# A change to a kernel

A Trainium2 kernel in raw Bass. Each change is traced through the code before it is run; then its result is given, and at the end why.

## The inputs

From the reference program:

~~~python
kernel_name = 'mk_dlrm_tower_d1_rec_r8_6b107f'
~~~

The reference program's inputs, by name, type and shape:

~~~text
r_dense_features: float32 [512, 128]
ids: int32 [512, 26]
tbl_0: float32 [125000, 128]
tbl_1: float32 [12500, 128]
tbl_2: float32 [1000, 128]
tbl_3: float32 [12500, 128]
tbl_4: float32 [1000, 128]
tbl_5: float32 [1250, 128]
tbl_6: float32 [1000, 128]
tbl_7: float32 [12500, 128]
tbl_8: float32 [1250, 128]
tbl_9: float32 [1250, 128]
tbl_10: float32 [12500, 128]
tbl_11: float32 [1250, 128]
tbl_12: float32 [1250, 128]
tbl_13: float32 [1000, 128]
tbl_14: float32 [1000, 128]
tbl_15: float32 [1250, 128]
tbl_16: float32 [1250, 128]
tbl_17: float32 [1000, 128]
tbl_18: float32 [1000, 128]
tbl_19: float32 [12500, 128]
tbl_20: float32 [1250, 128]
tbl_21: float32 [12500, 128]
tbl_22: float32 [12500, 128]
tbl_23: float32 [1000, 128]
tbl_24: float32 [1000, 128]
tbl_25: float32 [1250, 128]
W_top1: float32 [607, 512]
b_top1: float32 [512]
W_top2: float32 [512, 256]
b_top2: float32 [256]
W_top3: float32 [256, 1]
~~~

## The kernel

This version passes the check below.

~~~python
from contextlib import ExitStack
import numpy as np
import concourse.bass as bass
from concourse import mybir
F32 = mybir.dt.float32
F32R = mybir.dt.float32r
I32 = mybir.dt.int32
I16 = mybir.dt.int16
ALU = mybir.AluOpType
ACT = mybir.ActivationFunctionType
P = 128
BATCH, DIM, FIELDS = 512, 128, 26
TILES = BATCH // P
SLOTS = FIELDS + 1
HALF = (SLOTS - 1) // 2
ETS = SLOTS + 1
H1, H2 = 512, 256
ONEHOT = [2, 4, 6, 13, 14, 17, 18, 23, 24, 5, 8, 9, 11]
CHUNKS = [8, 8, 8, 8, 8, 8, 8, 8, 8, 10, 10, 10, 10]
NOH = len(ONEHOT)
CH_MAX = max(CHUNKS)
ROW_COLS = CH_MAX
GATHERED = [f for f in range(FIELDS) if f not in ONEHOT]
GROUP = [2, 4, 4, 3]
GROUPS = len(GROUP)
GROUP_AT = [sum(GROUP[:i]) for i in range(GROUPS + 1)]
DENSE_SLOT = 1
SET_SLOT = [0, 2, 4, 6, 8, 10, 12]
GROUP_SLOT = [14, 16, 20, 24]
assert GROUP_AT[-1] == len(GATHERED) and SLOTS % 2 == 1
RAWS = 3
SETS = [[0], [1, 2], [3, 4], [5, 6], [7, 8], [9, 10], [11, 12]]
SET_COUNT = len(SETS)
def unit_columns(u):
    n = [CHUNKS[j] for j in SETS[u // 2]]
    half, rest = min(n) // 2, (min(n) + max(n)) // 2
    cs = [*range(half), *range(min(n), rest)] if u % 2 == 0 else [*range(half, min(n)), *range(rest, max(n))]
    return [(c, s) for c in cs for s in range(len(n)) if c < n[s]]
UNITS = 2 * SET_COUNT
COLS = [unit_columns(u) for u in range(UNITS)]
COLS_MAX = max(len(q) for q in COLS)
MARKS = [[(c, [x for x, _ in q].index(c), [s for x, s in q if x == c][0], [x for x, _ in q].count(c))
          for c in sorted({x for x, _ in q})] for q in COLS]
TURN_BANKS = 3
PAUSES = (41, 43)
PARTS = 8
ACT_MARKS = [0, 0, 1, 1, 1, 1, 0, 1, 1, 1, 1, 1, 1, 1]
ACT_AT = [3, 3, 3, 3, 3, 3, 3, 3, 3, 3, 4, 4, 4, 4]
def by_act(u, m):
    return ACT_AT[u] <= m < ACT_AT[u] + ACT_MARKS[u]
DVE_MARKS = [len(MARKS[u]) - ACT_MARKS[u] for u in range(UNITS)]
NEAR = SLOTS - HALF
ZCH = 3
ZF = SLOTS // ZCH
ZK = ZF * HALF
AHEAD = ZF + HALF
BLK = 32
QUADS = P // BLK
NT1, NT2 = H1 // P, H2 // P
FROM = [0, 2 * P, 3 * P]
SIZE = [2 * P, P, P]
PLACE = [0, 0, P]
BLOCKS = len(SIZE)
def slot_fields():
    at = {DENSE_SLOT: 0}
    for slot, fields in zip(SET_SLOT, SETS):
        at.update({slot + s: 1 + ONEHOT[j] for s, j in enumerate(fields)})
    at.update({GROUP_SLOT[i] + k: 1 + GATHERED[GROUP_AT[i] + k] for i in range(GROUPS) for k in range(GROUP[i])})
    return [at[slot] for slot in range(SLOTS)]
def w1_pair_rows():
    of = slot_fields()
    rows = []
    for f in range(SLOTS):
        for step in range(1, HALF + 1):
            a, b = sorted((of[f], of[(f + step) % SLOTS]))
            if a == 0:
                rows.append(DIM + b - 1)
            else:
                i, j = a - 1, b - 1
                rows.append(DIM + FIELDS + i * FIELDS - i * (i + 1) // 2 + j - i - 1)
    return rows
def dlrm_tower(nc, ids, ids_oh, dense_t, oh_tables, tables, w1_pairs, w1_dense, w2, w3, b1, b2, ident, rows, out):
    ctx = ExitStack()
    with ctx:
        def sb(name, shape, dt=F32):
            return ctx.enter_context(nc.sbuf_tensor(name, shape, dt))
        def psum(name, shape):
            return ctx.enter_context(nc.psum_tensor(name, shape, F32))
        def sem(name):
            return ctx.enter_context(nc.semaphore(name))
        ids_sb = sb("ids_sb", [P, TILES * FIELDS], I32)
        ids_bc = sb("ids_bc", [P, NOH, BATCH], I16)
        ident_sb = sb("ident_sb", [P, P])
        rows_sb = sb("rows_sb", [P, 2 * ROW_COLS + 1])
        raw = sb("raw", [P, RAWS, COLS_MAX * DIM])
        hi = sb("hi", [P, 2, COLS_MAX * DIM], F32R)
        lo = sb("lo", [P, 2, COLS_MAX * DIM], F32R)
        onehot = sb("onehot", [P, 2, COLS_MAX * BATCH], F32R)
        dist = sb("dist", [P, 2 * BATCH])
        vecs = sb("vecs", [P, BATCH, ETS])
        dense = sb("dense", [P, BATCH])
        got = sb("got", [P, TILES, len(GATHERED), DIM])
        zfull = sb("zfull", [P, SLOTS + HALF, BLK])
        pairs = sb("pairs", [P, SLOTS, HALF])
        zt = sb("zt", [ZK, ZCH, 2 * P])
        w1p_sb = sb("w1p_sb", [ZK, ZCH, H1])
        w1d_sb = sb("w1d_sb", [P, 2, H1])
        w2_sb = sb("w2_sb", [P, NT1, H2])
        w3_sb = sb("w3_sb", [P, NT2])
        b1_sb = sb("b1_sb", [P, NT1])
        b2_sb = sb("b2_sb", [P, NT2])
        h1 = sb("h1", [P, NT1, 2 * P])
        h2 = dist[:].rearrange("p (m b) -> p m b", m=NT2)
        y_sb = sb("y_sb", [P, TILES])
        turn_ps = [psum(f"turn_ps{i}", [P, 512]) for i in range(TURN_BANKS)]
        gram_banks = psum("gram_ps", [P, 2, 512])
        gram_ps = gram_banks[:].rearrange("p s (b g) -> p (s b) g", g=BLK)
        zt_ps = psum("zt_ps", [P, 512])
        h1_banks = psum("h1_ps", [P, 2, 512])
        h1_ps = [h1_banks[:, i, :] for i in range(2)]
        set_banks = [h1_banks, gram_banks]
        banks_of = [h1_ps, h1_ps, turn_ps[1:3]]
        h1_at = [[banks_of[g][n // 2][:, n % 2 * SIZE[g]:(n % 2 + 1) * SIZE[g]] for n in range(NT1)] for g in range(BLOCKS)]
        h2_at = [[banks_of[g][m][:, 0:SIZE[g]] for m in range(NT2)] for g in range(BLOCKS)]
        y_ps = zt_ps[:, ZCH * P:ZCH * P + TILES]
        zt0_ps = turn_ps[0][0:ZK, 0:P]
        blank = sem("blank")
        ids_in = sem("ids_in")
        rows_in = sem("rows_in")
        bc_in = [sem(f"bc_in{k}") for k in range(SET_COUNT)]
        table_in = [sem(f"table_in{u}") for u in range(UNITS)]
        table0_in = sem("table0_in")
        ident_in = sem("ident_in")
        dense_in = sem("dense_in")
        weights_in = sem("weights_in")
        dense_moved = sem("dense_moved")
        gathered = [[sem(f"gathered{t}_{i}") for i in range(GROUPS)] for t in range(TILES)]
        hi_ready = sem("hi_ready")
        lo_ready = sem("lo_ready")
        oh_dve = sem("oh_dve")
        dist_ready = sem("dist_ready")
        oh_act = sem("oh_act")
        looked_up = sem("looked_up")
        fixed_ready = sem("fixed_ready")
        turned = sem("turned")
        vecs_moved = sem("vecs_moved")
        gram_done = sem("gram_done")
        z_ready = sem("z_ready")
        near_ready = sem("near_ready")
        pairs_ready = sem("pairs_ready")
        zt_done = sem("zt_done")
        zt_ready = sem("zt_ready")
        zt0_ready = sem("zt0_ready")
        w1_summed = sem("w1_summed")
        h1_done = sem("h1_done")
        h1a_ready = sem("h1a_ready")
        h1b_ready = sem("h1b_ready")
        h2_done = sem("h2_done")
        h2_ready = sem("h2_ready")
        h2_far_ready = sem("h2_far_ready")
        y_done = sem("y_done")
        y_ready = sem("y_ready")
        out_done = sem("out_done")
        def walk(f0, f1):
            z = zfull[:]
            return bass.AP(z.tensor, z.offset + BLK + (BLK + 1) * f0, [z.ap[0], [BLK + 1, f1 - f0], [BLK, HALF]])
        def width(u):
            return len(COLS[u]) * DIM
        def dve_marks(u, m):
            return sum(DVE_MARKS[:u]) + sum(not by_act(u, i) for i in range(m))
        def act_marks(u, m):
            return sum(ACT_MARKS[:u]) + sum(by_act(u, i) for i in range(m))
        def mark_of(u, q):
            return [c for c, _, _, _ in MARKS[u]].index(COLS[u][q][0])
        def columns(u, m):
            c, q, s, n = MARKS[u][m]
            j = SETS[u // 2][s]
            there = onehot[:, u % 2, q * BATCH:(q + n) * BATCH].rearrange("p (n b) -> p n b", n=n)
            return there, ids_bc[:, j:j + n, :]
        block = ctx.enter_context(nc.Block())
        @block.sync
        def _(sp):
            sp.dma_start(ids_bc[:, 0:len(SETS[0]), :], ids_oh[0:len(SETS[0])].rearrange("(o j) b -> o j b", o=1).to_broadcast(
                [P, len(SETS[0]), BATCH])).then_inc(bc_in[0], 16)
            sp.dma_start(ids_sb[:], ids).then_inc(ids_in, 16)
            for u in range(1, UNITS):
                if u >= RAWS:
                    sp.wait_ge(lo_ready, u - RAWS + 1)
                sp.dma_start(raw[:, u % RAWS, 0:width(u)], oh_tables[u]).then_inc(table_in[u], 16)
                if u == 1:
                    sp.dma_start(ident_sb[:], ident).then_inc(ident_in, 16)
                if u % 2 == 1 and u < UNITS - 1:
                    k = u // 2 + 1
                    j, n = SETS[k][0], len(SETS[k])
                    sp.dma_start(ids_bc[:, j:j + n, :], ids_oh[j:j + n].rearrange("(o j) b -> o j b", o=1).to_broadcast(
                        [P, n, BATCH])).then_inc(bc_in[k], 16)
            sp.dma_start(dense[:], dense_t).then_inc(dense_in, 16)
            for there, here in ((w1p_sb, w1_pairs), (w1d_sb, w1_dense), (w2_sb, w2), (w3_sb, w3), (b1_sb, b1), (b2_sb, b2)):
                sp.dma_start(there[:], here).then_inc(weights_in, 16)
            sp.wait_ge(y_ready, 1)
            sp.dma_start(out, y_sb[:]).then_inc(out_done, 16)
            sp.wait_ge(out_done, 16)
        @block.gpsimd
        def _(pool):
            pool.wait_ge(ids_in, 16)
            for t in range(TILES):
                for i, k in ((i, k) for i in range(GROUPS) for k in range(GROUP_AT[i], GROUP_AT[i + 1])):
                    at = t * FIELDS + GATHERED[k]
                    if t * len(GATHERED) + k in PAUSES:
                        pool.wait_ge(gram_done, PAUSES.index(t * len(GATHERED) + k) + 1)
                    nc.gpsimd.indirect_dma_start(
                        out=got[:, t, k, :], out_offset=None, in_=tables[k],
                        in_offset=bass.IndirectOffsetOnAxis(ap=ids_sb[:, at:at + 1], axis=0),
                    ).then_inc(gathered[t][i], 16)
        @block.scalar
        def _(act):
            half = width(0) // 2
            act.dma_start(rows_sb[:], rows).then_inc(rows_in, 16)
            act.dma_start(raw[:, 0, 0:half], oh_tables[0][:, 0:half]).then_inc(table0_in, 16)
            act.dma_start(raw[:, 0, half:width(0)], oh_tables[0][:, half:]).then_inc(table_in[0], 16)
            def split(u):
                if u >= 2:
                    act.wait_ge(looked_up, u - 1)
                if u == 0:
                    act.wait_ge(table0_in, 16)
                    nc.scalar.activation(hi[:, 0, 0:half], raw[:, 0, 0:half], ACT.Copy).then_inc(hi_ready, 1)
                    act.wait_ge(table_in[0], 16)
                    nc.scalar.activation(hi[:, 0, half:width(0)], raw[:, 0, half:width(0)], ACT.Copy).then_inc(hi_ready, 1)
                else:
                    act.wait_ge(table_in[u], 16)
                    nc.scalar.activation(hi[:, u % 2, 0:width(u)], raw[:, u % RAWS, 0:width(u)], ACT.Copy).then_inc(hi_ready, 1)
            def mark(u):
                act.wait_ge(rows_in, 16)
                act.wait_ge(bc_in[u // 2], 16)
                for m in range(ACT_AT[u], ACT_AT[u] + ACT_MARKS[u]):
                    c, _, _, fields = MARKS[u][m]
                    there, row_numbers = columns(u, m)
                    far = dist[:, 0:fields * BATCH].rearrange("p (n b) -> p n b", n=fields)
                    n = act_marks(u, m)
                    if n > 0:
                        act.wait_ge(oh_act, n)
                    nc.scalar.activation(far, row_numbers, ACT.Square, bias=rows_sb[:, ROW_COLS + c:ROW_COLS + c + 1]
                                         ).then_inc(dist_ready, 1)
                    act.wait_ge(dist_ready, n + 1)
                    nc.scalar.activation(there, far, ACT.Relu, bias=rows_sb[:, 2 * ROW_COLS:], scale=-1.0
                                         ).then_inc(oh_act, 1)
            def move_looked_up(k, b0=0, b1=BATCH):
                act.wait_ge(looked_up, 2 * k + 2)
                at, n = SET_SLOT[k], len(SETS[k])
                nc.scalar.activation(vecs[:, b0:b1, at:at + n], set_banks[k % 2][:, 0:n, b0:b1].rearrange("d s b -> d b s"),
                                     ACT.Copy).then_inc(fixed_ready, 1)
            def move_group(t, i):
                act.wait_ge(turned, GROUPS * t + i + 1)
                nc.scalar.activation(
                    vecs[:, t * P:(t + 1) * P, GROUP_SLOT[i]:GROUP_SLOT[i] + GROUP[i]],
                    turn_ps[(GROUPS * t + i) % TURN_BANKS][:, 0:GROUP[i] * P].rearrange("d (s b) -> d b s", s=GROUP[i]),
                    ACT.Copy).then_inc(vecs_moved, 1)
            def relu_h1a(g):
                act.wait_ge(h1_done, 2 * g + 1)
                for n in range(NT1 // 2):
                    nc.scalar.activation(h1[:, n, PLACE[g]:PLACE[g] + SIZE[g]], h1_at[g][n], ACT.Relu, bias=b1_sb[:, n:n + 1]
                                         ).then_inc(h1a_ready, 1)
            def relu_h2(g):
                act.wait_ge(h2_done, NT2 * g + 1)
                nc.scalar.activation(h2[:, 0, FROM[g]:FROM[g] + SIZE[g]], h2_at[g][0], ACT.Relu, bias=b2_sb[:, 0:1]
                                     ).then_inc(h2_ready, 1)
            def near_pairs(t):
                act.wait_ge(z_ready, 2 * t + 1)
                if t > 0:
                    act.wait_ge(zt_done, t)
                nc.scalar.activation(pairs[:, 0:NEAR, :], walk(0, NEAR), ACT.Copy).then_inc(near_ready, 1)
            split(0)
            mark(0)
            split(1)
            mark(1)
            split(2)
            mark(2)
            move_looked_up(0)
            split(3)
            mark(3)
            move_group(0, 0)
            split(4)
            mark(4)
            move_looked_up(1)
            move_group(0, 1)
            split(5)
            mark(5)
            split(6)
            mark(6)
            move_looked_up(2)
            move_group(0, 2)
            split(7)
            mark(7)
            move_group(0, 3)
            split(8)
            mark(8)
            move_looked_up(3)
            move_group(1, 0)
            split(9)
            mark(9)
            move_group(1, 1)
            split(10)
            mark(10)
            move_looked_up(4)
            move_group(1, 2)
            split(11)
            mark(11)
            split(12)
            mark(12)
            move_looked_up(5)
            move_group(1, 3)
            split(13)
            mark(13)
            move_looked_up(6, 0, P)
            move_looked_up(6, P, BATCH)
            act.wait_ge(weights_in, 6 * 16)
            move_group(2, 0)
            move_group(2, 1)
            near_pairs(0)
            move_group(2, 2)
            near_pairs(1)
            move_group(2, 3)
            relu_h1a(0)
            relu_h2(0)
            move_group(3, 0)
            near_pairs(2)
            move_group(3, 1)
            move_group(3, 2)
            move_group(3, 3)
            relu_h1a(1)
            act.wait_ge(z_ready, 2 * (TILES - 1) + 1)
            act.wait_ge(zt_done, TILES - 1)
            nc.scalar.activation(pairs[:, 0:ZF, :], walk(0, ZF), ACT.Copy).then_inc(near_ready, 1)
            act.wait_ge(z_ready, 2 * (TILES - 1) + 2)
            nc.scalar.activation(pairs[:, ZF:NEAR, :], walk(ZF, NEAR), ACT.Copy).then_inc(near_ready, 1)
            act.wait_ge(zt_done, TILES)
            nc.scalar.activation(zt[:, 0, P:], zt0_ps, ACT.Copy).then_inc(zt0_ready, 1)
            relu_h2(1)
            relu_h1a(2)
            relu_h2(2)
            act.wait_ge(y_done, 1)
            nc.scalar.activation(y_sb[:], y_ps, ACT.Copy).then_inc(y_ready, 1)
        @block.vector
        def _(dve):
            nc.vector.memset(h1[:, 0, :], 0.0).then_inc(blank, 1)
            dve.wait_ge(rows_in, 16)
            for u in range(UNITS):
                if u % 2 == 0:
                    dve.wait_ge(bc_in[u // 2], 16)
                if u >= 2:
                    dve.wait_ge(looked_up, u - 1)
                for m, (c, _, _, _) in enumerate(MARKS[u]):
                    if by_act(u, m):
                        continue
                    there, row_numbers = columns(u, m)
                    nc.vector.tensor_scalar(there, row_numbers, rows_sb[:, c:c + 1], None, ALU.is_equal).then_inc(oh_dve, 1)
                dve.wait_ge(hi_ready, u + 2)
                nc.vector.tensor_tensor(lo[:, u % 2, 0:width(u)], raw[:, u % RAWS, 0:width(u)],
                                        hi[:, u % 2, 0:width(u)], ALU.subtract).then_inc(lo_ready, 1)
            dve.wait_ge(dense_in, 16)
            nc.vector.tensor_copy(vecs[:, :, DENSE_SLOT], dense[:]).then_inc(dense_moved, 1)
            dve.wait_ge(weights_in, 6 * 16)
            nc.vector.tensor_tensor(w1d_sb[:, 0, :], w1d_sb[:, 0, :], w1d_sb[:, 1, :], ALU.add).then_inc(w1_summed, 1)
            def pair_products(t):
                dve.wait_ge(gram_done, t + 1)
                if t > 0:
                    dve.wait_ge(near_ready, t)
                    dve.wait_ge(pairs_ready, t)
                nc.vector.transpose(zfull[:, 0:SLOTS, :], gram_ps[:, :, 0:SLOTS].rearrange("q b g -> q g b")
                                    ).then_inc(z_ready, 1)
                nc.vector.transpose(zfull[:, SLOTS:, :], gram_ps[:, :, 0:HALF].rearrange("q b g -> q g b")
                                    ).then_inc(z_ready, 1)
                dve.wait_ge(z_ready, 2 * t + 2)
                if t > 0:
                    dve.wait_ge(zt_done, t)
                nc.vector.tensor_copy(pairs[:, NEAR:, :], walk(NEAR, SLOTS)).then_inc(pairs_ready, 1)
            def zt_copy(t):
                dve.wait_ge(zt_done, t + 1)
                if t == 2:
                    dve.wait_ge(h1_done, 2)
                at = t % 2 * P
                nc.vector.tensor_copy(zt[:, :, at:at + P], zt_ps[0:ZK, 0:ZCH * P].rearrange("k (c b) -> k c b", c=ZCH)
                                      ).then_inc(zt_ready, 1)
            def relu_h1b(g):
                dve.wait_ge(h1_done, 2 * g + 2)
                for n in range(NT1 // 2, NT1):
                    nc.vector.tensor_scalar(h1[:, n, PLACE[g]:PLACE[g] + SIZE[g]], h1_at[g][n], b1_sb[:, n:n + 1], 0.0,
                                            ALU.add, ALU.max).then_inc(h1b_ready, 1)
            def relu_h2_far(g):
                dve.wait_ge(h2_done, NT2 * g + 2)
                nc.vector.tensor_scalar(h2[:, 1, FROM[g]:FROM[g] + SIZE[g]], h2_at[g][1], b2_sb[:, 1:2], 0.0, ALU.add, ALU.max
                                        ).then_inc(h2_far_ready, 1)
            pair_products(0)
            zt_copy(0)
            pair_products(1)
            zt_copy(1)
            relu_h1b(0)
            relu_h2_far(0)
            pair_products(2)
            zt_copy(2)
            relu_h1b(1)
            dve.wait_ge(gram_done, TILES)
            dve.wait_ge(near_ready, TILES - 1)
            dve.wait_ge(pairs_ready, TILES - 1)
            for row, g0, g1 in ((0, 0, AHEAD), (AHEAD, AHEAD, SLOTS), (SLOTS, 0, HALF)):
                nc.vector.transpose(zfull[:, row:row + g1 - g0, :], gram_ps[:, :, g0:g1].rearrange("q b g -> q g b")
                                    ).then_inc(z_ready, 1)
            dve.wait_ge(z_ready, 2 * (TILES - 1) + 3)
            dve.wait_ge(zt_done, TILES - 1)
            nc.vector.tensor_copy(pairs[:, NEAR:, :], walk(NEAR, SLOTS)).then_inc(pairs_ready, 1)
            dve.wait_ge(zt_done, TILES + 1)
            nc.vector.tensor_copy(zt[:, 1:, P:], zt_ps[0:ZK, P:ZCH * P].rearrange("k (c b) -> k c b", c=ZCH - 1)
                                  ).then_inc(zt_ready, 1)
            relu_h2_far(1)
            relu_h1b(2)
            relu_h2_far(2)
        @block.tensor
        def _(pe):
            def look_up(u):
                banks = set_banks[u // 2 % 2]
                if u >= 4 and u % 2 == 0:
                    pe.wait_ge(fixed_ready, u // 2 - 1)
                for q, (c, s) in enumerate(COLS[u]):
                    m = mark_of(u, q)
                    if by_act(u, m):
                        pe.wait_ge(oh_act, act_marks(u, m) + 1)
                    else:
                        pe.wait_ge(oh_dve, dve_marks(u, m) + 1)
                    if q == 0:
                        pe.wait_ge(hi_ready, u + 2 if u > 0 else 1)
                    if u == 0 and q == len(COLS[0]) // 2:
                        pe.wait_ge(hi_ready, 2)
                    nc.tensor.matmul(banks[:, s, :], hi[:, u % 2, q * DIM:(q + 1) * DIM],
                                     onehot[:, u % 2, q * BATCH:(q + 1) * BATCH], start=(c == 0), stop=False)
                pe.wait_ge(lo_ready, u + 1)
                for q, (c, s) in enumerate(COLS[u]):
                    last = nc.tensor.matmul(banks[:, s, :], lo[:, u % 2, q * DIM:(q + 1) * DIM],
                                            onehot[:, u % 2, q * BATCH:(q + 1) * BATCH], start=False,
                                            stop=(c == CHUNKS[SETS[u // 2][s]] - 1))
                last.then_inc(looked_up, 1)
            def keep_busy(bank, moved):
                pe.wait_ge(vecs_moved, moved)
                nc.tensor.matmul(turn_ps[bank][:, 0:H2], ident_sb[:], w2_sb[:, 0, :], start=True, stop=True)
            def turn_group(t, i):
                n = GROUPS * t + i
                pe.wait_ge(gathered[t][i], 16 * GROUP[i])
                if n >= TURN_BANKS:
                    pe.wait_ge(vecs_moved, n + 1 - TURN_BANKS)
                for k in range(GROUP[i]):
                    last = nc.tensor.transpose(turn_ps[n % TURN_BANKS][:, k * P:(k + 1) * P], got[:, t, GROUP_AT[i] + k, :],
                                               ident_sb[:])
                last.then_inc(turned, 1)
            def gram(t, part=0, parts=1):
                if part == 0:
                    pe.wait_ge(vecs_moved, GROUPS * t + GROUPS)
                    if t > 0:
                        pe.wait_ge(z_ready, 2 * t)
                for b in range(BLK * part // parts, BLK * (part + 1) // parts):
                    for j in range(QUADS):
                        v = vecs[:, t * P + BLK * j + b, 0:SLOTS]
                        last = nc.tensor.matmul(gram_ps[BLK * j:BLK * j + SLOTS, b, 0:SLOTS], v, v,
                                                start=True, stop=True)
                if part == parts - 1:
                    last.then_inc(gram_done, 1)
            def turn_pairs(t, c0=0):
                pe.wait_ge(near_ready, t + 1 if c0 == 0 else t + 2)
                for c in range(c0, ZCH):
                    if ZF * (c + 1) > NEAR >= ZF * c:
                        pe.wait_ge(pairs_ready, t + 1)
                    last = nc.tensor.transpose(zt_ps[0:ZK, c * P:(c + 1) * P],
                                               pairs[:, ZF * c:ZF * (c + 1), :].rearrange("b f s -> b (f s)"),
                                               ident_sb[:])
                last.then_inc(zt_done, 1)
            def layer1_dense(g, parts=range(NT1)):
                for n in parts:
                    nc.tensor.matmul(h1_at[g][n], w1d_sb[:, 0, n * P:(n + 1) * P], dense[:, FROM[g]:FROM[g] + SIZE[g]],
                                     start=(n % 2 == 0), stop=False, skip_group_check=True)
            def layer1_pairs_of_tile(t, parts=range(NT1)):
                pe.wait_ge(zt_ready, t + 1)
                for n in parts:
                    for c in range(ZCH):
                        last = nc.tensor.matmul(h1_at[0][n][:, t * P:(t + 1) * P], w1p_sb[:, c, n * P:(n + 1) * P],
                                                zt[:, c, t * P:(t + 1) * P],
                                                start=False, stop=(c == ZCH - 1), skip_group_check=True)
                    if t == 1 and n % 2 == 1:
                        last.then_inc(h1_done, 1)
            def layer1_pairs(g, c0=0, parts=range(NT1)):
                pe.wait_ge(zt_ready, g + 2)
                for n in parts:
                    for c in range(c0, ZCH):
                        last = nc.tensor.matmul(h1_at[g][n], w1p_sb[:, c, n * P:(n + 1) * P],
                                                zt[:, c, PLACE[g]:PLACE[g] + SIZE[g]],
                                                start=False, stop=(c == ZCH - 1), skip_group_check=True)
                    if n % 2 == 1:
                        last.then_inc(h1_done, 1)
            def layer2(g):
                for m in range(NT2):
                    for n in range(NT1):
                        if m == 0 and n == 0:
                            pe.wait_ge(h1a_ready, NT1 // 2 * (g + 1))
                        if m == 0 and n >= NT1 // 2:
                            pe.wait_ge(h1b_ready, NT1 // 2 * g + n - NT1 // 2 + 1)
                        last = nc.tensor.matmul(h2_at[g][m], w2_sb[:, n, m * P:(m + 1) * P],
                                                h1[:, n, PLACE[g]:PLACE[g] + SIZE[g]],
                                                start=(n == 0), stop=(n == NT1 - 1))
                    last.then_inc(h2_done, 1)
            def layer3(t):
                for m in range(NT2):
                    pe.wait_ge(h2_far_ready if m else h2_ready, max(1, t))
                    last = nc.tensor.matmul(y_ps[:, t:t + 1], h2[:, m, t * P:(t + 1) * P], w3_sb[:, m:m + 1],
                                            start=(m == 0), stop=(m == NT2 - 1))
                if t == TILES - 1:
                    last.then_inc(y_done, 1)
            pe.wait_ge(blank, 1)
            for _ in range(5):
                nc.tensor.matmul(turn_ps[2][:, 0:2 * P], h1[:, 0, 0:P], h1[:, 0, :], start=True, stop=True)
            look_up(0)
            look_up(1)
            look_up(2)
            pe.wait_ge(ident_in, 16)
            turn_group(0, 0)
            look_up(3)
            turn_group(0, 1)
            look_up(4)
            look_up(5)
            turn_group(0, 2)
            look_up(6)
            turn_group(0, 3)
            look_up(7)
            turn_group(1, 0)
            look_up(8)
            turn_group(1, 1)
            look_up(9)
            turn_group(1, 2)
            look_up(10)
            look_up(11)
            turn_group(1, 3)
            look_up(12)
            look_up(13)
            turn_group(2, 0)
            pe.wait_ge(fixed_ready, SET_COUNT)
            pe.wait_ge(dense_moved, 1)
            gram(0, 0, PARTS)
            gram(0, 1, PARTS)
            pe.wait_ge(weights_in, 6 * 16)
            pe.wait_ge(w1_summed, 1)
            pe.wait_ge(fixed_ready, SET_COUNT + 1)
            layer1_dense(0, [0])
            gram(0, 2, PARTS)
            gram(0, 3, PARTS)
            layer1_dense(0, [1])
            gram(0, 4, PARTS)
            gram(0, 5, PARTS)
            layer1_dense(0, [2])
            gram(0, 6, PARTS)
            turn_group(2, 1)
            gram(0, 7, PARTS)
            layer1_dense(0, [3])
            turn_group(2, 2)
            keep_busy(2, 2 * GROUPS + 1)
            gram(1, 0, PARTS)
            gram(1, 1, PARTS)
            turn_pairs(0)
            gram(1, 2, PARTS)
            gram(1, 3, PARTS)
            gram(1, 4, PARTS)
            layer1_pairs_of_tile(0, [0])
            gram(1, 5, PARTS)
            gram(1, 6, PARTS)
            gram(1, 7, PARTS)
            layer1_pairs_of_tile(0, [1])
            layer1_pairs_of_tile(0, [2])
            turn_group(2, 3)
            turn_pairs(1)
            layer1_pairs_of_tile(0, [3])
            layer1_pairs_of_tile(1)
            layer2(0)
            gram(2, 0, PARTS)
            gram(2, 1, PARTS)
            pe.wait_ge(h2_ready, 1)
            pe.wait_ge(h2_far_ready, 1)
            layer1_dense(1, [0])
            gram(2, 2, PARTS)
            layer1_dense(1, [1])
            gram(2, 3, PARTS)
            layer3(0)
            gram(2, 4, PARTS)
            layer1_dense(1, [2])
            gram(2, 5, PARTS)
            layer3(1)
            gram(2, 6, PARTS)
            layer1_dense(1, [3])
            gram(2, 7, PARTS)
            turn_group(3, 0)
            turn_group(3, 1)
            turn_group(3, 2)
            turn_pairs(2)
            turn_group(3, 3)
            pe.wait_ge(vecs_moved, GROUPS * (TILES - 1) + 2)
            layer1_dense(2, [0])
            layer1_pairs(1, parts=[0])
            gram(3, 0, PARTS)
            gram(3, 1, PARTS)
            layer1_dense(2, [1])
            layer1_pairs(1, parts=[1])
            gram(3, 2, PARTS)
            gram(3, 3, PARTS)
            layer1_dense(2, [2])
            layer1_pairs(1, parts=[2])
            gram(3, 4, PARTS)
            gram(3, 5, PARTS)
            layer1_dense(2, [3])
            layer1_pairs(1, parts=[3])
            gram(3, 6, PARTS)
            gram(3, 7, PARTS)
            layer2(1)
            pe.wait_ge(near_ready, TILES)
            nc.tensor.transpose(zt0_ps, pairs[:, 0:ZF, :].rearrange("b f s -> b (f s)"), ident_sb[:]).then_inc(zt_done, 1)
            turn_pairs(TILES - 1, 1)
            pe.wait_ge(zt0_ready, 1)
            for n in range(NT1):
                nc.tensor.matmul(h1_at[2][n], w1p_sb[:, 0, n * P:(n + 1) * P], zt[:, 0, P:],
                                 start=False, stop=False, skip_group_check=True)
            layer1_pairs(2, c0=1)
            layer3(2)
            layer2(2)
            layer3(TILES - 1)
def kernel(**inputs):
    import concourse.bacc as bacc
    from concourse.bass_utils import run_bass_kernel_spmd
    a = {k: np.asarray(v) for k, v in inputs.items()}
    ids = a["ids"]
    w1 = a["W_top1"]
    row_of = (np.arange(P)[:, None] + P * np.arange(CH_MAX)[None, :]).astype(np.float32)
    rows = np.concatenate([row_of, -row_of, np.ones((P, 1), np.float32)], axis=1)
    arrays = {
        "ids": ids.reshape(P, TILES * FIELDS),
        "ids_oh": np.concatenate([ids[:, f].reshape(P, TILES).T.reshape(BATCH) for f in ONEHOT]).reshape(NOH, BATCH).astype(np.int16),
        "dense_t": a["r_dense_features"].reshape(P, TILES, DIM).transpose(2, 1, 0).reshape(DIM, BATCH),
        "w1_pairs": w1[w1_pair_rows()].reshape(ZCH, ZK, H1).transpose(1, 0, 2),
        "w1_dense": np.stack([w1[:DIM], w1[-DIM:]], axis=1),
        "w2": a["W_top2"].reshape(NT1, P, H2).transpose(1, 0, 2),
        "w3": a["W_top3"].reshape(NT2, P).T,
        "b1": a["b_top1"].reshape(NT1, P).T,
        "b2": a["b_top2"].reshape(NT2, P).T,
        "ident": np.eye(P, dtype=np.float32),
        "rows": rows,
    }
    padded = [np.concatenate([a[f"tbl_{f}"], np.zeros((n * P - len(a[f"tbl_{f}"]), DIM), np.float32)])
              for f, n in zip(ONEHOT, CHUNKS)]
    for u in range(UNITS):
        arrays[f"oh_{u}"] = np.concatenate([padded[SETS[u // 2][s]][c * P:(c + 1) * P] for c, s in COLS[u]], axis=1)
    for f in GATHERED:
        arrays[f"tbl_{f}"] = a[f"tbl_{f}"]
    arrays = {k: np.ascontiguousarray(v) for k, v in arrays.items()}
    nc = bacc.Bacc("TRN2", target_bir_lowering=False, num_devices=1)
    d = {k: nc.dram_tensor(k, v.shape, mybir.dt.from_np(v.dtype), kind="ExternalInput").ap()
         for k, v in arrays.items()}
    y = nc.dram_tensor("y", (BATCH, 1), F32, kind="ExternalOutput").ap()
    dlrm_tower(nc, d["ids"], d["ids_oh"], d["dense_t"], [d[f"oh_{u}"] for u in range(UNITS)],
               [d[f"tbl_{f}"] for f in GATHERED], d["w1_pairs"], d["w1_dense"], d["w2"], d["w3"],
               d["b1"], d["b2"], d["ident"], d["rows"], y.rearrange("(p t) o -> p (t o)", t=TILES))
    r = run_bass_kernel_spmd(nc, [arrays], core_ids=[0])
    return r.results[0]["y"]
~~~

## The check

Each version is built for the chip and then run in the instruction-level simulator with its race detector on. The run must end, and the outputs must be finite and agree with the reference within bounds. A version can fail by a data race, a semaphore race, a deadlock, NaN or inf, wrong values, a read of memory that it has not written, or a refusal by the build. The simulator fills memory that was never written with NaN and refuses most reads of bytes that still belong to an earlier tile.

## Change 1, to the kernel above

~~~diff
--- before.py
+++ after.py
@@ -27,6 +27,10 @@
 DENSE_SLOT = 1
 SET_SLOT = [0, 2, 4, 6, 8, 10, 12]
 GROUP_SLOT = [14, 16, 20, 24]
+BY_DVE = [(2, 1), (2, 2), (2, 3), (3, 0), (3, 1)]
+BY_PE = [(t, i) for t in range(TILES) for i in range(GROUPS) if (t, i) not in BY_DVE]
+PE_GROUPS = [sum(u <= t for u, _ in BY_PE) for t in range(TILES)]
+DVE_GROUPS = [sum(u <= t for u, _ in BY_DVE) for t in range(TILES)]
 assert GROUP_AT[-1] == len(GATHERED) and SLOTS % 2 == 1
 RAWS = 3
 SETS = [[0], [1, 2], [3, 4], [5, 6], [7, 8], [9, 10], [11, 12]]
@@ -144,6 +148,7 @@
         fixed_ready = sem("fixed_ready")
         turned = sem("turned")
         vecs_moved = sem("vecs_moved")
+        dve_turned = sem("dve_turned")
         gram_done = sem("gram_done")
         z_ready = sem("z_ready")
         near_ready = sem("near_ready")
@@ -250,10 +255,11 @@
                 nc.scalar.activation(vecs[:, b0:b1, at:at + n], set_banks[k % 2][:, 0:n, b0:b1].rearrange("d s b -> d b s"),
                                      ACT.Copy).then_inc(fixed_ready, 1)
             def move_group(t, i):
-                act.wait_ge(turned, GROUPS * t + i + 1)
+                n = BY_PE.index((t, i))
+                act.wait_ge(turned, n + 1)
                 nc.scalar.activation(
                     vecs[:, t * P:(t + 1) * P, GROUP_SLOT[i]:GROUP_SLOT[i] + GROUP[i]],
-                    turn_ps[(GROUPS * t + i) % TURN_BANKS][:, 0:GROUP[i] * P].rearrange("d (s b) -> d b s", s=GROUP[i]),
+                    turn_ps[n % TURN_BANKS][:, 0:GROUP[i] * P].rearrange("d (s b) -> d b s", s=GROUP[i]),
                     ACT.Copy).then_inc(vecs_moved, 1)
             def relu_h1a(g):
                 act.wait_ge(h1_done, 2 * g + 1)
@@ -315,16 +321,11 @@
             move_looked_up(6, P, BATCH)
             act.wait_ge(weights_in, 6 * 16)
             move_group(2, 0)
-            move_group(2, 1)
             near_pairs(0)
-            move_group(2, 2)
             near_pairs(1)
-            move_group(2, 3)
             relu_h1a(0)
             relu_h2(0)
-            move_group(3, 0)
             near_pairs(2)
-            move_group(3, 1)
             move_group(3, 2)
             move_group(3, 3)
             relu_h1a(1)
@@ -361,6 +362,15 @@
             nc.vector.tensor_copy(vecs[:, :, DENSE_SLOT], dense[:]).then_inc(dense_moved, 1)
             dve.wait_ge(weights_in, 6 * 16)
             nc.vector.tensor_tensor(w1d_sb[:, 0, :], w1d_sb[:, 0, :], w1d_sb[:, 1, :], ALU.add).then_inc(w1_summed, 1)
+            def turn_group(t, i):
+                dve.wait_ge(gathered[t][i], 16 * GROUP[i])
+                for r in range(QUADS):
+                    for c in range(QUADS):
+                        last = nc.vector.transpose(
+                            vecs[BLK * c:BLK * (c + 1), t * P + BLK * r:t * P + BLK * (r + 1),
+                                 GROUP_SLOT[i]:GROUP_SLOT[i] + GROUP[i]].rearrange("d b s -> d s b"),
+                            got[BLK * r:BLK * (r + 1), t, GROUP_AT[i]:GROUP_AT[i + 1], BLK * c:BLK * (c + 1)])
+                last.then_inc(dve_turned, 1)
             def pair_products(t):
                 dve.wait_ge(gram_done, t + 1)
                 if t > 0:
@@ -390,12 +400,17 @@
                 dve.wait_ge(h2_done, NT2 * g + 2)
                 nc.vector.tensor_scalar(h2[:, 1, FROM[g]:FROM[g] + SIZE[g]], h2_at[g][1], b2_sb[:, 1:2], 0.0, ALU.add, ALU.max
                                         ).then_inc(h2_far_ready, 1)
+            turn_group(2, 1)
+            turn_group(2, 2)
             pair_products(0)
             zt_copy(0)
+            turn_group(2, 3)
             pair_products(1)
             zt_copy(1)
+            turn_group(3, 0)
             relu_h1b(0)
             relu_h2_far(0)
+            turn_group(3, 1)
             pair_products(2)
             zt_copy(2)
             relu_h1b(1)
@@ -442,7 +457,7 @@
                 pe.wait_ge(vecs_moved, moved)
                 nc.tensor.matmul(turn_ps[bank][:, 0:H2], ident_sb[:], w2_sb[:, 0, :], start=True, stop=True)
             def turn_group(t, i):
-                n = GROUPS * t + i
+                n = BY_PE.index((t, i))
                 pe.wait_ge(gathered[t][i], 16 * GROUP[i])
                 if n >= TURN_BANKS:
                     pe.wait_ge(vecs_moved, n + 1 - TURN_BANKS)
@@ -452,7 +467,9 @@
                 last.then_inc(turned, 1)
             def gram(t, part=0, parts=1):
                 if part == 0:
-                    pe.wait_ge(vecs_moved, GROUPS * t + GROUPS)
+                    pe.wait_ge(vecs_moved, PE_GROUPS[t])
+                    if DVE_GROUPS[t] > 0:
+                        pe.wait_ge(dve_turned, DVE_GROUPS[t])
                     if t > 0:
                         pe.wait_ge(z_ready, 2 * t)
                 for b in range(BLK * part // parts, BLK * (part + 1) // parts):
@@ -553,11 +570,10 @@
             gram(0, 5, PARTS)
             layer1_dense(0, [2])
             gram(0, 6, PARTS)
-            turn_group(2, 1)
             gram(0, 7, PARTS)
             layer1_dense(0, [3])
-            turn_group(2, 2)
-            keep_busy(2, 2 * GROUPS + 1)
+            keep_busy(2, len(BY_PE[:PE_GROUPS[2]]))
+            keep_busy(2, len(BY_PE[:PE_GROUPS[2]]))
             gram(1, 0, PARTS)
             gram(1, 1, PARTS)
             turn_pairs(0)
@@ -570,7 +586,6 @@
             gram(1, 7, PARTS)
             layer1_pairs_of_tile(0, [1])
             layer1_pairs_of_tile(0, [2])
-            turn_group(2, 3)
             turn_pairs(1)
             layer1_pairs_of_tile(0, [3])
             layer1_pairs_of_tile(1)
@@ -591,12 +606,9 @@
             gram(2, 6, PARTS)
             layer1_dense(1, [3])
             gram(2, 7, PARTS)
-            turn_group(3, 0)
-            turn_group(3, 1)
             turn_group(3, 2)
+            turn_group(3, 3)
             turn_pairs(2)
-            turn_group(3, 3)
-            pe.wait_ge(vecs_moved, GROUPS * (TILES - 1) + 2)
             layer1_dense(2, [0])
             layer1_pairs(1, parts=[0])
             gram(3, 0, PARTS)
~~~

### Trace

1. The diff, in order.
 - Constants: BY_DVE lists five groups and BY_PE the other eleven, with cumulative counts PE_GROUPS and DVE_GROUPS.
 - New semaphore dve_turned.
 - ACT move_group: the index becomes n = BY_PE.index, which changes the `turned` value and the turn_ps bank.
 - ACT order: moves (2,1), (2,2), (2,3), (3,0) and (3,1) are gone.
 - DVE gains turn_group: 16 block transposes from got into vecs, incrementing dve_turned.
 - DVE program: five turn_group calls placed among pair_products, zt_copy and the relus.
 - PE turn_group: the same new index.
 - PE gram: waits PE_GROUPS[t] on vecs_moved and DVE_GROUPS[t] on dve_turned.
 - PE program: five turn_group calls gone, a second keep_busy added, turn_group(3,3) moved ahead of turn_pairs(2), and `pe.wait_ge(vecs_moved, GROUPS * (TILES - 1) + 2)` removed.

2. Counts. BY_PE is (0,0..3) as n=0..3, (1,0..3) as 4..7, (2,0)=8, (3,2)=9, (3,3)=10. PE_GROUPS = [4, 8, 9, 11] and DVE_GROUPS = [0, 0, 3, 5]. PE issues its groups in that order and ACT moves them in that order, so `turned` reaches n+1 exactly when group n is turned. Banks n % 3: (2,0) in turn_ps[2], (3,2) in turn_ps[0], (3,3) in turn_ps[1].

3. Are the DVE transposes correct in place and value? For r=0, c=1, i=1: the input is got[0:32, t, 2:6, 32:64], shape [32, 4, 32]; the output is vecs[32:64, t*128:t*128+32, 16:20] seen as d s b, also [32, 4, 32]. Each 32x32 block gives out[d, s, b] = in[b, s, d], what the PE transpose followed by the ACT move gave. The last trip r=c=3 covers partitions 96..127 and batches 96..127. The 16 trips tile the 128x128 square once. The Trainium skill's VectorE page allows 32x32 blocks only, and these are that. There is one SBUF input, so the two-quadrant hang does not apply. Input and output starting in different quadrants is, on that page, only a cause for holding an instruction. Both tensors are F32 in SBUF.

4. Are the transposes ordered with their neighbours? `dve.wait_ge(gathered[t][i], 16 * GROUP[i])` is the full total of the group's DMAs, so all rows have landed. No transpose reads another's output. Only the last increments dve_turned, and the VectorE queue is strict FIFO. ACT's writes to vecs touch other slots (0 and 2..13, and 14,15 for group 0) or other groups, so the elements are disjoint. gram(2) waits dve_turned 3, meaning (2,1), (2,2), (2,3); gram(3) waits 5, adding (3,0) and (3,1). DVE calls them in that order. Every slot of tiles 2 and 3 is written before its gram.

5. Can the new DVE order deadlock? turn_group(2,1) and (2,2) need gathers with flat index below 41, so no pause. Then pair_products(0) needs gram_done 1; gram(0) needs vecs_moved 4 and no DVE group. (2,3) ends at index 38, and (3,0) at 40: no pause either. (3,1) holds indexes 41..44, which pause for gram_done 1 and 2. DVE reaches it after pair_products(1), which already waited for gram_done 2. relu_h2_far(0) before it needs layer2(0), which PE reaches without gram(2). gram(2) needs dve_turned 3, already given by then. No cycle appears.

6. ACT side. After move_group(2,0): near_pairs(0), near_pairs(1), relu_h1a(0), relu_h2(0), near_pairs(2), move_group(3,2), move_group(3,3), relu_h1a(1). near_pairs(2) needs z_ready 5 from pair_products(2), after gram(2). Move (3,2) needs `turned` 10, which PE gives after gram(2,7) with only gathers and vecs_moved 7 as waits. That closes too.

7. The keep_busy calls both wait vecs_moved 9, so (2,0) has left turn_ps[2] before they write it. Nobody reads their result, and both are on PE. The next user of that bank is layer1_dense(2,[2]), also PE. In order.

8. PE turn_group reuse: n=9 waits vecs_moved 7, meaning groups 0..6 moved, and group 6 was the last in bank 0. n=10 waits 8, and group 7 was the last in bank 1. Reuse between groups is covered.

9. What did the removed wait guard? banks_of[2] is turn_ps[1:3], so h1_at[2][0] is turn_ps[1][:, 0:128]. In the old numbering bank 1 was last used by n=13, group (3,1), and the wait for 14 meant that this group had been moved. Now bank 1 is last used by (3,3), n=10: PE transposes fill turn_ps[1][:, 0:384], and ACT reads those columns in move_group(3,3), raising vecs_moved to 11. Does anything make PE wait for 11 before layer1_dense(2,[0])?

10. The PE order is turn_group(3,2), turn_group(3,3), turn_pairs(2), layer1_dense(2,[0]), layer1_pairs(1,[0]), gram(3,0). turn_group(3,3) waits only for 8. turn_pairs(2) waits near_ready 3 and pairs_ready 3. near_ready 3 comes from near_pairs(2), which ACT issues before both moves, so it says nothing about them. pairs_ready 3 is DVE's copy in pair_products(2), and DVE waits on nothing that follows these moves. layer1_dense itself contains no wait. The wait for vecs_moved 11 is in gram(3,0), after the write.

11. So the matmul with start=True writes turn_ps[1][:, 0:128] while ACT's read of turn_ps[1][:, 0:384] is unordered with it: same bytes, same bank, all quadrants. The PSUM page of the Trainium skill says the hardware does not arbitrate a TensorE write against a ScalarE read in one bank and quadrant. If ACT comes late, the turned field in slot 24 is also replaced by layer-1 sums.

12. Remaining places. layer1_dense(2,[1]) follows gram(3,0) and its wait for 11, so it is safe. layer1_dense(2,[2]) and [3] use turn_ps[2], moved at 9. zt0_ps in turn_ps[0] comes after gram(3), so (3,2) has been moved. Only part 0 is exposed.

13. Weighing: the arithmetic, the slots and the dve_turned counts hold, and no deadlock or illegal operand was found. The missing order between move_group(3,3) and layer1_dense(2,[0]) exists on every schedule, so a race detector should report it whatever the timing. Wrong values would depend on timing and rank below. The forecast is a data race on turn_ps[1].

Verdict before the run: it fails with a data race (chance of passing: 4 in 100).

### Result

The version failed with a data race.

~~~text
PsumBankConflict: PSUM bank conflict (core 0): PE WRITE(turn_ps1) and the earlier Activation READ(turn_ps1) both use PSUM bank 1, partitions 0-31, and nothing orders them: the earlier instruction is Activation instruction #65 and engine PE is only synchronized with Activation instructions through #63.
Prior Instruction I-425 : ACT Activation wait:S[turned]>=11 out=[dt.float32@vecs_set+10776:[[14336, 128], [28, 128], [1, 3]]] in=[dt.float32@turn_ps1_set:[[512, 128], [1, 128], [128, 3]], 0, 1, 0] func=ActivationFunctionType.Copy  update:S[vecs_moved]++1
Current Instruction I-1593 :  PE Matmult out=[dt.float32@turn_ps1_set:[[512, 128], [1, 128]]] in=[dt.float32@dense_set+384:[[512, 128], [1, 128]], dt.float32@w1d_sb_set:[[1024, 128], [1, 128]]] start_tensor_calc=True stop_tensor_calc=False tile_size=(128, 128) tile_position=(0, 0) 
~~~

## Trying a fix

Steps 9 to 11 found it: ACT #65, I-425 with turned>=11, is move_group(3, 3); PE I-1593 is layer1_dense(2, [0]), and PE has synchronized only through #63. A repair supplies vecs_moved 11 before that matmul, because gram(3, 0) waits too late.

~~~diff
--- before.py
+++ after.py
@@ -610,4 +610,5 @@
             turn_group(3, 3)
             turn_pairs(2)
+            pe.wait_ge(vecs_moved, PE_GROUPS[TILES - 1])
             layer1_dense(2, [0])
             layer1_pairs(1, parts=[0])
~~~

PE_GROUPS[3] is 11, the count raised by move_group(3, 3), so the read of turn_ps[1] ends before the matmul. The new risk is a deadlock, but both PE turns and gram(2) precede the wait, and ACT needs nothing issued after it. Bank 2 was moved at 9, and zt0_ps follows gram(3). A later fault hidden by this stop remains possible, yet the transposes and counts have been checked. Chance of passing: 92 in 100.

The patched version passed the check.

The run confirms that the wait for 11 before `layer1_dense(2, [0])` orders that matmul after ACT's read, without a deadlock or a second fault in the simulator; the patched version was not run on a chip. It cures the fault and keeps the moved turns. It gives up the overlap of `move_group(3, 3)` with `layer1_dense(2, [0])` and `layer1_pairs(1, parts=[0])`. By the code, issuing the dense matmul directly after `gram(3, 0, PARTS)`, still ahead of `layer1_dense(2, [1])`, would be another mend; it was not run.

## Why change 1 failed

The deciding rule is that a PE write and an ACT access to one PSUM bank and quadrant must be ordered. It is in the message and on the Trainium skill's PSUM page, which says that such a collision raises `PSUM_COLLISION` and can give wrong data. Before the change, the deleted `pe.wait_ge(vecs_moved, GROUPS * (TILES - 1) + 2)` stood ahead of the matmul and gave that order. The version was not run on a chip.

The trace in hindsight. The forecast was right. Steps 9 to 11 decided it, and they hold. Recounted: slot 24 of tile 3 lies at 384 * 28 + 24 = 10776, the message's offset, and the pauses at 41 and 43 fall inside group (3,1), indexes 41 to 44.

One side remark in step 3 is false: the VectorE page does not name an input and output in different quadrants as a cause for holding. It compares an instruction's inputs with the start quadrant last read from that memory, and its output with the one last written. The forecast does not rest on it.

The failing run stops at the conflict, so it does not by itself settle the transposes or the absence of deadlock. The patched version keeps those lines and passes, which bears out, for the simulator, the values, the order and the absence of a deadlock claimed in steps 3 to 6. The overwritten slot 24 in step 11 was not run.

To carry over. When a change renumbers a rotation over PSUM banks or drops a wait, recompute which group last used each bank, and check that a wait covering its reader stands before the first later matmul that writes that bank, also where it does so under another name.
